# A change to a kernel

A Trainium2 kernel in raw Bass. Each change is traced through the code before it is run; then its result is given, and at the end why.

## The inputs

From the reference program:

~~~python
kernel_name = 'mk_macaron_d1_jaxref_r8_80d7d2'
~~~

The reference program's inputs, by name, type and shape:

~~~text
L0_attn_x: float32 [8, 1024, 128]
L0_attn_Wq: float32 [128, 128]
L0_attn_bq: float32 [128]
L0_attn_Wk: float32 [128, 128]
L0_attn_bk: float32 [128]
L0_attn_Wv: float32 [128, 128]
L0_attn_bv: float32 [128]
L0_attn_Wp: float32 [128, 128]
L0_attn_bp: float32 [128]
L0_ffn_gate_w: float32 [128, 16]
L0_ffn_gate_b: float32 [16]
L0_ffn_w1: float32 [16, 128, 176]
L0_ffn_b1: float32 [16, 176]
L0_ffn_w3: float32 [16, 128, 176]
L0_ffn_b3: float32 [16, 176]
L0_ffn_w2: float32 [16, 176, 128]
L0_ffn_b2: float32 [16, 128]
L0_ffn_sw1: float32 [128, 352]
L0_ffn_sb1: float32 [352]
L0_ffn_sw3: float32 [128, 352]
L0_ffn_sb3: float32 [352]
L0_ffn_sw2: float32 [352, 128]
L0_ffn_sb2: float32 [128]
~~~

## The kernel

This version passes the check below. Parts that the changes do not touch are left out, as marked.

~~~python
from contextlib import ExitStack, contextmanager
import concourse.bass as bass
from concourse import mybir
F32 = mybir.dt.float32
F32R = mybir.dt.float32r
BF16 = mybir.dt.bfloat16
I32 = mybir.dt.int32
U32 = mybir.dt.uint32
ACT = mybir.ActivationFunctionType
ALU = mybir.AluOpType
AX = mybir.AxisListType.X
ds = bass.ds
P = 128
D = 128
HEAD_DIM = 8
E = 16
INTER = 176
UP = 2 * INTER
SH = 352
GROUPS = 8
GT = 8
TILES = GROUPS * GT
TOKENS = TILES * P
K_TOP = 2
SLOT_TILES = TOKENS * K_TOP // P + E
PAIRS = SLOT_TILES // 2
# ... lines 27 to 29 left out
ROW = D + 2
CHUNK = 4
CHUNKS = TILES // CHUNK
FEAT = [(0, 128), (128, 128), (256, 96)]
A0 = 96
A1 = INTER - A0
EPS = 1e-5
RING = 8
SENT_EARLY = 3
REGION = TOKENS + P
# ... lines 40 to 45 left out
def phase(nc):
    sems = []
    def sem(name):
        sems.append(nc.alloc_semaphore(name=name))
# ... lines 50 to 53 left out
def wait(eng, sem, value):
    if not (isinstance(value, int) and value <= 0):
        eng.wait_ge(sem, value)
def build(nc, x, wq, bq, wk, bk, wv, bv, wp, bp, gate_w, gate_b, w1, b1, w3, b3, w2, b2,
          sw1, sb1, sw3, sb3, sw2, sb2, out, xs_dram, ys_dram, resid, x3, xhat_t):
    top = ExitStack()
    with top:
        def sb(name, shape, dt=F32, ctx=top):
            return ctx.enter_context(nc.sbuf_tensor(name, shape, dt))
        def ps(name, shape, ctx, dt=F32):
            return ctx.enter_context(nc.psum_tensor(name, shape, dt))
        def sem(name):
            return top.enter_context(nc.semaphore(name))
        class W:
# ... lines 68 to 77 stand in the diff
        k.bq = sb("bq_s", [P, 1])
# ... lines 79 to 84 stand in the diff
        k.iota_j = sb("iota_j", [P, 2])
        k.region = sb("region", [P, E])
# ... lines 87 to 103 left out
        for n, src in enumerate((x_v, x3_v)):
            with ExitStack() as ctx:
# ... lines 106 to 110 left out
                                     for m in ("rec", "second"))
                r_.slot = [sb(f"slot{n}{q}", [P, TILES], I32, ctx) for q in range(K_TOP)]
# ... lines 113 to 123 stand in the diff
                attention(nc, k, sb, ps, resid_v, ys_v, x3_v)
        rs = sb("rs", [P, GROUPS, GT, D])
        experts(nc, k, sb, ps, 1, xs_dram, ys_dram, (rs, resid_v))
        combine(nc, sb, rs, ys_v, out_v)
# ... lines 128 to 147 stand in the diff
                     for m, b in enumerate((bk, bv))]
        k.staged.append((k.rawa[r:r + 1, 2 * D:].rearrange("a (t n) -> a t n", t=4),
                         bp.rearrange("(a t n) -> a t n", a=1, t=1).to_broadcast([1, 4, D])))
def setup(nc, k, xs_dram, src, xrow, wq, bq, wk, wv, wp, gate_w, gate_b, sb1, sb3):
    with phase(nc) as sem:
# ... lines 153 to 159 left out
        with nc.Block() as block:
# ... lines 161 to 193 left out
                          allow_small_or_imprecise_dtypes=True)
            @block.vector
# ... lines 196 to 202 stand in the diff
                dve.wait_ge(cleared, 1)
                dve.memset(k.onesr[0:33].bitcast(F32), 1.0)
            @block.scalar
            def _(act):
# ... lines 207 to 219 left out
def norm_and_gate(nc, k, sb, ps, n, src, xrow, r_, xs, xt_v, weights):
    with phase(nc) as sem, ExitStack() as ctx:
# ... lines 222 to 224 left out
        mv, ve = sb(f"a{n}_mv", [P, GT, 2], ctx=ctx), sb(f"a{n}_ve", [P, GT], ctx=ctx)
        rs = [sb(f"a{n}_rs{r}", [P, GT], ctx=ctx) for r in range(2)]
        nm = [sb(f"a{n}_nm{r}", [P, GT], ctx=ctx) for r in range(2)]
        lgt, dev, ex = (sb(f"a{n}_{m}", [P, GT, E], ctx=ctx) for m in ("lgt", "dev", "ex"))
# ... lines 229 to 255 stand in the diff
            for g in (-1, 0, 1):
                step(g, g)
            with eng.Fori(0, 2) as i:
                step(2, 2 * i + 2)
                step(3, 2 * i + 3)
            for g in (6, 7, 8, 9):
# ... lines 262 to 295 stand in the diff
                    if s < 0:
                        if weights:
                            sp.wait_ge(zeroed, 1)
                            load_weights(0, 0)
                            for dst, part in k.staged:
                                sp.dma_start(dst, part).then_inc(staged, 16)
# ... lines 302 to 315 left out
            @block.vector
            def _(dve):
# ... lines 318 to 325 stand in the diff
                    front, top2, place_ = s < 7, 1 <= s < 9, s >= 2
                    h1, h2 = ds((g - 1) * GT, GT), ds((g - 2) * GT, GT)
                    if front:
                        dve.wait_ge(in_ready[r], turn(s + 1, g if isinstance(g, int) else g + 1,
                                                      r))
                        dve.sem_inc(passed, 1)
# ... lines 332 to 334 left out
                        last.then_inc(stats, 1)
                    if place_:
                        base = r_.base[s % 2]
                        dve.wait_ge(counted, g - 1)
                        dve.tensor_tensor(
                            place[:], pc[s % 2][:, 0:GT * E].rearrange("p (t e) -> p t e", e=E),
                            base[:].unsqueeze(1).to_broadcast([P, GT, E]), ALU.add
                            ).then_inc(placed, 1)
                        dve.tensor_tensor(r_.base[(s + 1) % 2][:], base[:],
                                          pc[s % 2][:, GT * E:(GT + 1) * E], ALU.add)
                        dve.wait_ge(summed, g - 1)
                        dve.reciprocal(r_.rec[:, h2], ssum[:]).then_inc(recd, 1)
                    if front:
                        dve.wait_ge(stats, g + 2)
                        dve.sem_inc(passed, 1)
                        for t in range(GT):
                            last = dve.bn_aggr(mv[:, t], st[:, t])
                        last.then_inc(aggr, 1)
                    if place_:
                        dve.wait_ge(placed, g - 1)
# ... lines 355 to 358 left out
                    if front:
                        dve.wait_ge(aggr, g + 2)
                        dve.tensor_scalar(ve[:], mv[:, :, 1], EPS, None, ALU.add
                                          ).then_inc(var, 1)
                    if top2:
                        if s == 1:
                            dve.wait_ge(k.gate_in, 32)
                        dve.wait_ge(gate, g)
                        dve.tensor_tensor(
                            lgt[:], pl[(s - 1) % 2][:, 0:GT * E].rearrange("p (t e) -> p t e",
                                                                           e=E),
                            k.gb[:].unsqueeze(1).to_broadcast([P, GT, E]), ALU.add
                            ).then_inc(lg_ready, 1)
                    if place_:
                        dve.wait_ge(picked, g - 1)
# ... lines 374 to 377 left out
                        dve.tensor_scalar(xrow[:, h2, D + 1:D + 2], r_.rec[:, h2].unsqueeze(2),
                                          0.5, None, ALU.mult).then_inc(weighted, 1)
# ... lines 380 to 404 left out
                    if front:
                        dve.wait_ge(rstd, g + 2)
                        dve.scalar_tensor_tensor(nm[r][:], mv[:, :, 0], -1.0, rs[r][:],
                                                 ALU.mult, ALU.mult).then_inc(nmr, 1)
                    if top2:
                        iota = k.iota_e[:].unsqueeze(1).to_broadcast([P, GT, E])
                        dve.wait_ge(idx_ready, g)
                        for q, oh in enumerate(r_.onehot):
                            last = dve.tensor_tensor(
# ... lines 414 to 424 stand in the diff
                                          r_.onehot[1][:, h1], ALU.add).then_inc(masked, 1)
                        dve.wait_ge(ex_ready, g)
                        dve.reduce_sum(ssum[:], ex[:], AX).then_inc(summed, 1)
                    if weights and s == 9:
                        for m, (raw, h, l) in enumerate(k.halves):
                            dve.wait_ge(shi, m + 1)
                            dve.tensor_tensor(l, raw, h.bitcast(F32), ALU.subtract)
                        dve.wait_ge(shi, len(k.halves) + 1)
# ... lines 433 to 436 left out
            def _(pool):
# ... lines 438 to 442 left out
                for g in range(-1, 10):
                    if g < 7:
                        pool.wait_ge(var, g + 2)
                        wait(pool, xh_ready, g)
                        pool.tensor_tensor(rs[(g + 1) % 2][:], ve[:], k.nhalf[:], ALU.pow
# ... lines 448 to 456 stand in the diff
                        pool.wait_ge(kept[g % 2], 16 * (g // 2))
# ... lines 458 to 463 left out
            def _(act):
# ... lines 465 to 467 left out
                def step(s, g):
# ... lines 469 to 480 left out
                    if s < 7:
                        r = (s + 1) % 2
                        act.wait_ge(nmr, g + 2)
                        wait(act, xpose, g)
                        if s >= 1:
                            act.wait_ge(kept[r], turn(s + 1, g if isinstance(g, int) else g + 1,
                                                      r) - 16)
                        act.sem_inc(passed, 1)
                        xg = xrow[:, ds((g + 1) * GT, GT), 0:D]
                        for t in range(GT):
                            last = act.activation(xh[r][:, t], xg[:, t], ACT.Identity,
# ... lines 492 to 505 stand in the diff
                            act.activation(h, raw, ACT.Copy).then_inc(shi, 1)
                        act.activation(k.bkvp[0:33], k.rawa[:], ACT.Copy).then_inc(shi, 1)
# ... lines 508 to 510 left out
            def _(pe):
                def step(s, g):
                    if 0 <= s < 8:
                        r = s % 2
                        if s == 0:
                            pe.wait_ge(k.gate_in, 32)
                        pe.wait_ge(xt_ready, g + 1)
                        wait(pe, lg_ready, g - 1)
                        for t in range(GT):
                            last = pe.matmul(pl[r][:, t * E:(t + 1) * E],
# ... lines 521 to 526 stand in the diff
                        m = r_.mask[:, ds((g - 1) * GT, GT)].rearrange("p t e -> p (t e)")
                        pe.matmul(pc[r][:, 0:GT * E], k.tri[:], m, start=True, stop=False,
                                  skip_group_check=True)
                        for v in range(1, GT + 1):
                            last = pe.matmul(pc[r][:, v * E:(GT + 1) * E], k.onesb[:],
                                             m[:, 0:(GT + 1 - v) * E], start=False, stop=v == GT,
                                             skip_group_check=True)
                        last.then_inc(counted, 1)
                    if s < 7:
                        r = (s + 1) % 2
                        pe.wait_ge(xh_ready, g + 2)
                        wait(pe, xt_ready, g)
# ... lines 539 to 541 left out
                        last.then_inc(xpose, 1)
                steps(pe, step)
def share(nc, k, sb, ps, n, src, xrow, r_, xs, xt_v, resid):
    with phase(nc) as sem, ExitStack() as ctx:
        def t(name, shape, dt=F32):
            return sb(f"r{n}_{name}", shape, dt, ctx)
# ... lines 548 to 550 left out
        which, at = t("which", [P, 2]), t("at", [P, 2])
        words = t("words", [1, WORDS])
        xt_in = [t(f"xt{r}", [P, 512]) for r in range(2)]
        rx = [t(f"rx{r}", [P, CHUNK, D]) for r in range(2)]
        ro = [t(f"ro{r}", [P, CHUNK, D]) for r in range(2)]
# ... lines 556 to 572 stand in the diff
        stored = [sem(f"s{n}_st{r}") for r in range(2)]
        def steps(eng, step, first=-1, after=1):
            for c in range(first, 4):
                step(c, c)
            with eng.Fori(0, 5) as i:
                step(4, 2 * i + 4)
                step(5, 2 * i + 5)
            for c in range(14, CHUNKS + after):
                step(c, c)
        def turn(c, cv, r):
            return 16 * (c // 2 + 1) if isinstance(cv, int) else 8 * (cv - r) + 16
# ... lines 584 to 589 left out
        with nc.Block() as block:
# ... lines 591 to 655 left out
            def _(dve):
# ... lines 657 to 660 left out
                    dve.wait_ge(chain, links[0])
# ... lines 662 to 669 stand in the diff
                link(dve.tensor_scalar(need[:], need[:], 63.5, 1.0 / P, ALU.add, ALU.mult))
                link(dve.tensor_scalar(need[:], need[:], MAGIC, MAGIC, ALU.add, ALU.subtract))
                link(dve.tensor_tensor_scan(ends[:], k.ones_e[:], need[:], 0.0, ALU.mult,
# ... lines 673 to 693 left out
                dve.tensor_copy(k.tile_at[:], p_tab[0:1, 1, 0:SLOT_TILES]).then_inc(tab_done, 1)
                def step(c, cv):
                    for f in range(3):
                        m, mv = 3 * c + f, 3 * cv + f
                        if 0 <= c < CHUNKS:
# ... lines 699 to 714 stand in the diff
                            dve.tensor_tensor(xtl[r][:], xt_in[r][:], xth[r][:].bitcast(F32),
# ... lines 716 to 736 stand in the diff
                act.activation(wtop[:], r_.second[:], ACT.Exp).then_inc(exp2, 1)
                def step(c, cv):
                    for f in range(3):
                        m, mv = 3 * c + f, 3 * cv + f
                        if 0 <= c < CHUNKS:
                            w = FEAT[f][1]
                            act.wait_ge(up_h, mv + 1)
# ... lines 744 to 755 stand in the diff
                                                          else cv + 1, r))
                            wait(act, up, 3 * cv)
                            act.activation(xth[r][:], xt_in[r][:], ACT.Copy).then_inc(hi, 1)
                steps(act, step)
            @block.tensor
            def _(pe):
                def step(c, cv):
                    for f in range(3):
                        m, mv = 3 * c + f, 3 * cv + f
                        if 0 <= c < CHUNKS:
# ... lines 766 to 769 left out
                            for g in range(2):
                                wait(pe, (silu, aa)[g], mv - 1)
                                cols = slice(g * SH + o, g * SH + o + w)
                                parts = ((k.sw13h, xth), (k.sw13h, xtl), (k.sw13l, xth))
                                for q, (w_, x_) in enumerate(parts):
                                    last = pe.matmul(p_hg[(2 * m + g) % 4][0:w], w_[:, cols],
                                                     x_[r][:], start=q == 0, stop=q == 2)
                                last.then_inc((up_h, up)[g], 1)
# ... lines 778 to 795 stand in the diff
                    pe.matmul(p_tab[0:1, m, 0:P], col[:, 0:1], k.ident[:], start=True, stop=True)
                    last = pe.matmul(p_tab[0:1, m, P:SLOT_TILES], col[:, 1:2],
# ... lines 798 to 801 left out
def experts(nc, k, sb, ps, n, xs, ys, beside=None):
    with phase(nc) as sem, ExitStack() as ctx:
        xin = [sb(f"e{n}_x{r}", [P, 2, ROW], ctx=ctx) for r in range(RING)]
        y = [sb(f"e{n}_y{r}", [P, 2, D], ctx=ctx) for r in range(RING)]
        xth = [sb(f"e{n}_xth{r}", [P, 2 * P], F32R, ctx) for r in range(2)]
# ... lines 807 to 821 stand in the diff
        sent = [sem(f"e{n}_sent{r}") for r in range(RING)]
        rows = xs.rearrange("(j p) c -> p j c", p=P)
        LOOPED = (PAIRS - RING) // RING
        TAIL = HEAD + RING * LOOPED
        def steps(eng, step, last):
            for j in range(-1, HEAD):
                step(j, j)
            with eng.Fori(0, LOOPED) as i:
                for u in range(RING):
                    step(HEAD + u, RING * i + (HEAD + u))
            for j in range(TAIL, last):
                step(j, j)
        with nc.Block() as block:
# ... lines 835 to 857 left out
            def _(pool):
# ... lines 859 to 867 left out
                for r in range(RING):
                    pool.wait_ge(sent[r], 32 * (PAIRS // RING))
# ... lines 870 to 901 stand in the diff
            def _(act):
                def step(j, jv):
                    if j < PAIRS - 1:
# ... lines 905 to 911 stand in the diff
                        wait(act, aa, jv - 1)
                        act.activation(sil[r][:], p_u[r][:, :, 0:INTER], ACT.Silu
                                       ).then_inc(silu, 1)
                    if 1 <= j < PAIRS + 1:
# ... lines 916 to 931 stand in the diff
                def load_experts(first, pairs):
                    expert.clear()
                    _, got = nc.values_load_multi_w_load_instructions(
# ... lines 935 to 941 left out
                def step(j, jv):
                    if j < PAIRS - 1:
# ... lines 944 to 951 left out
                        last.then_inc(xpose, 1)
                    if 0 <= j < PAIRS:
                        r = j % 2
                        pe.wait_ge(xlo, jv + 1)
                        wait(pe, aa, jv - 1)
                        for t in range(2):
# ... lines 958 to 965 stand in the diff
                        last.then_inc(up, 1)
# ... lines 967 to 973 stand in the diff
                                last = pe.transpose(p_a[0:A0, q * P:(q + 1) * P],
                                                    a[r][:, t, o:o + A0], k.ident[:])
# ... lines 976 to 993 stand in the diff
                    step(j, j)
# ... lines 995 to 1010 left out
        st, mv = sb("t_st", [P, GT, 6], ctx=ctx), sb("t_mv", [P, GT, 2], ctx=ctx)
# ... lines 1012 to 1024 left out
        def steps(eng, step):
            for g in (-2, -1, 0, 1):
                step(g, g)
            with eng.Fori(0, 2) as i:
                step(2, 2 * i + 2)
                step(3, 2 * i + 3)
            for g in (6, 7, 8):
                step(g, g)
# ... lines 1033 to 1047 left out
                    sp.dma_start(group(x3, gv), tiles(gv)).then_inc(s["stored"], 16)
# ... lines 1049 to 1102 left out
                        dve.sem_inc(s["passed"], 1)
# ... lines 1104 to 1115 left out
                        dve.sem_inc(s["passed"], 1)
# ... lines 1117 to 1238 left out
        half, ysum, stored = sem("c_half"), sem("c_ysum"), sem("c_stored")
# ... lines 1240 to 1264 left out
def kernel(**inputs):
# ... lines 1266 to 1270 left out
    for name in INS:
        a = np.ascontiguousarray(inputs["L0_" + name])
        arrays["in_" + name] = a
        args.append(nc.dram_tensor("in_" + name, a.shape, mybir.dt.from_np(a.dtype),
                                   kind="ExternalInput").ap())
    shape = [GROUPS, GT * P, D]
    args.append(nc.dram_tensor("out", shape, F32, kind="ExternalOutput").ap())
    xs = nc.dram_tensor("xs", [XS_ROWS, ROW], F32).ap()
# ... lines 1279 to 1285 left out
~~~

## The check

Each version is built for the chip and then run in the instruction-level simulator with its race detector on. The run must end, and the outputs must be finite and agree with the reference within bounds. A version can fail by a data race, a semaphore race, a deadlock, NaN or inf, wrong values, a read of memory that it has not written, or a refusal by the build. The simulator fills memory that was never written with NaN and refuses most reads of bytes that still belong to an earlier tile.

## Change 1, to the kernel above

~~~diff
--- before.py
+++ after.py
@@ -68,10 +68,9 @@
             pass
         k = W()
         k.w13h, k.w13l = sb("w13h", [P, E * UP], F32R), sb("w13l", [P, E * UP], F32R)
-        k.w2hl = sb("w2hl", [A0 + 1, 2, E, 2 * D], F32R)
-        k.b13 = sb("b13", [P, E * UP], F32R)
+        k.w2 = sb("w2", [A0 + 1, 2, E, D])
         k.sw13h, k.sw13l = sb("sw13h", [P, 2 * SH], F32R), sb("sw13l", [P, 2 * SH], F32R)
-        k.sw2hl = sb("sw2hl", [P, 3, 2 * D], F32R)
+        k.sw2 = sb("sw2", [P, 3, D])
         k.sb13 = sb("sb13", [P, 2, 3])
         k.wq, k.wkv, k.wp = sb("wq_s", [P, D]), sb("wkv_s", [P, 2 * D]), sb("wp_s", [P, D])
         k.bkvp = sb("bkvp", [P, 6 * D], F32R)
@@ -79,6 +78,7 @@
         k.gw, k.gb = sb("gw_s", [P, E]), sb("gb_s", [P, E])
         k.ident = sb("ident", [P, P])
         k.onesr = sb("onesr", [P, P], F32R)
+        k.minus_mean, k.part = sb("minus_mean", [P, P]), sb("part", [P, P])
         k.tri, k.onesb = sb("tri", [P, P], BF16), sb("onesb", [P, P], BF16)
         k.blockdiag = sb("blockdiag", [P, P])
         k.iota_e, k.ones_e = sb("iota_e", [P, E]), sb("ones_e", [P, E])
@@ -113,11 +113,11 @@
                 r_.base = [sb(f"base{n}{q}", [P, E], ctx=ctx) for q in range(2)]
                 with ExitStack() as staging:
                     if n == 0:
-                        stage_weights(k, sb, staging, bk, bv, bp, sw1, sw3, sw2, sb2)
+                        stage_weights(k, sb, staging, bk, bv, bp, sw1, sw3, sw2, sb2, w2, b2)
                         setup(nc, k, xs_dram, src, xrow, wq, bq, wk, wv, wp, gate_w, gate_b,
                               sb1, sb3)
                     norm_and_gate(nc, k, sb, ps, n, src, xrow, r_, xs_dram, xt_v,
-                                  (w1, b1, w3, b3, w2, b2) if n == 0 else None)
+                                  (w1, b1, w3, b3) if n == 0 else None)
                 share(nc, k, sb, ps, n, src, xrow, r_, xs_dram, xt_v, resid_v)
             if n == 0:
                 experts(nc, k, sb, ps, n, xs_dram, ys_dram)
@@ -128,20 +128,20 @@
 def load_group(eng, src, xrow, g, done):
     eng.dma_start(xrow[:, ds(g * GT, GT), 0:D],
                   src[:, ds(g, 1)].rearrange("p b i d -> p (b i) d")).then_inc(done, 16)
-def stage_weights(k, sb, ctx, bk, bv, bp, sw1, sw3, sw2, sb2):
+def stage_weights(k, sb, ctx, bk, bv, bp, sw1, sw3, sw2, sb2, w2, b2):
     raws13 = sb("raws13", [P, 2 * SH], ctx=ctx)
-    raws2 = sb("raws2", [P, 3, D], ctx=ctx)
     k.rawa = sb("rawa", [33, 6 * D], ctx=ctx)
     k.halves = [
         (raws13[:], k.sw13h[:], k.sw13l[:]),
-        (raws2[:, 0:2], k.sw2hl[:, 0:2, 0:D], k.sw2hl[:, 0:2, D:2 * D]),
-        (raws2[0:97, 2], k.sw2hl[0:97, 2, 0:D], k.sw2hl[0:97, 2, D:2 * D]),
     ]
     k.staged = [
         (raws13[:, 0:SH], sw1), (raws13[:, SH:2 * SH], sw3),
-        (raws2[:, 0:2], sw2[0:256, :].rearrange("(c p) d -> p c d", p=P)),
-        (raws2[0:96, 2], sw2[256:SH, :]),
-        (raws2[96:97, 2], sb2.rearrange("(a n) -> a n", a=1)),
+        (k.sw2[:, 0:2], sw2[0:256, :].rearrange("(c p) d -> p c d", p=P)),
+        (k.sw2[0:96, 2], sw2[256:SH, :]),
+        (k.sw2[96:97, 2], sb2.rearrange("(a n) -> a n", a=1)),
+        (k.w2[0:A0, 0], w2[:, 0:A0, :].rearrange("e k d -> k e d")),
+        (k.w2[2 * A0 - INTER:A0, 1], w2[:, A0:INTER, :].rearrange("e k d -> k e d")),
+        (k.w2[A0:A0 + 1, 0], b2.rearrange("(a e) d -> a e d", a=1)),
     ]
     for r in (0, 32):
         k.staged += [(k.rawa[r:r + 1, m * D:(m + 1) * D], b.rearrange("(a n) -> a n", a=1))
@@ -196,7 +196,8 @@
             def _(dve):
                 dve.memset(k.rawa[:], 0.0)
                 dve.memset(k.onesr[:].bitcast(F32), 0.0).then_inc(cleared, 1)
-                dve.memset(k.b13[:].bitcast(F32), 0.0)
+                dve.memset(k.minus_mean[:], -1.0 / D)
+                dve.memset(k.part[:], 1.0 / D)
                 dve.memset(k.bkvp[:].bitcast(F32), 0.0)
                 for d in range(WORD):
                     dve.memset(k.digits[:, d:d + 1], float(E ** d))
@@ -229,27 +230,27 @@
         m8, i8 = sb(f"a{n}_m8", [P, GT, 8], ctx=ctx), sb(f"a{n}_i8", [P, GT, 8], U32, ctx)
         idx = sb(f"a{n}_idx", [P, GT, 2], ctx=ctx)
         pt = [ps(f"a{n}_pt{r}", [P, GT * P], ctx) for r in range(2)]
-        pl = [ps(f"a{n}_pl{r}", [P, 512], ctx) for r in range(2)]
-        pc = [ps(f"a{n}_pc{r}", [P, 512], ctx) for r in range(2)]
+        plc = [ps(f"a{n}_plc{r}", [P, 2, 256], ctx) for r in range(2)]
+        pl, pc = ([p[:, h] for p in plc] for h in range(2))
         ssum = sb(f"a{n}_ssum", [P, GT], ctx=ctx)
         place = sb(f"a{n}_place", [P, GT, E], ctx=ctx)
         prod = [sb(f"a{n}_prod{q}", [P, GT, E], ctx=ctx) for q in range(K_TOP)]
         at = sb(f"a{n}_at", [P, K_TOP, GT], ctx=ctx)
         if weights:
-            w1, b1, w3, b3, w2, b2 = weights
+            w1, b1, w3, b3 = weights
             raw13 = [sb(f"raw13{r}", [P, 2, UP], ctx=ctx) for r in range(2)]
-            raw2 = [sb(f"raw2{r}", [A0 + 1, 2, 2, D], ctx=ctx) for r in range(2)]
-            rawb = [sb(f"rawb{r}", [33, 2, UP], ctx=ctx) for r in range(2)]
+            rawb = [sb(f"rawb{r}", [P, 2, UP], ctx=ctx) for r in range(2)]
+            pw = ps("pw", [P, 2, 512], ctx)
         in_ready = k.first_in if n == 0 else [sem(f"a{n}_in{r}") for r in range(2)]
         kept = [sem(f"a{n}_kept{r}") for r in range(2)]
         xt_kept = [sem(f"a{n}_xtkept{r}") for r in range(2)]
         w_in = [sem(f"a{n}_win{r}") for r in range(2)]
         names = ("stats", "aggr", "var", "rstd", "nmr", "passed", "xh", "xpose", "xt", "gate",
                  "lgr", "maxed", "found", "idxr", "onehots", "devr", "exr", "summed", "whi",
-                 "blo", "wlo", "zeroed", "masked", "staged", "shi", "counted", "placed",
+                 "wmean", "wsum", "wlo", "zeroed", "masked", "staged", "shi", "counted", "placed",
                  "picked", "at", "slots", "recd", "weighted", "payload", "sent")
         (stats, aggr, var, rstd, nmr, passed, xh_ready, xpose, xt_ready, gate, lg_ready, maxed,
-         found, idx_ready, onehots, dev_ready, ex_ready, summed, whi, blo, wlo, zeroed, masked,
+         found, idx_ready, onehots, dev_ready, ex_ready, summed, whi, wmean, wsum, wlo, zeroed, masked,
          staged, shi, counted, placed, picked, at_ready, slots, recd, weighted, payload, sent) = (
             sem(f"a{n}_{s}") for s in names)
         def steps(eng, step):
@@ -262,34 +263,23 @@
                 step(g, g)
         def turn(s, g, r):
             return 16 * (s // 2 + 1) if isinstance(g, int) else 8 * (g - r) + 16
-        def wslices(r, g):
-            es = ds(2 * g, 2)
+        def wslice(r, g):
             w13h, w13l = (w[:, ds(2 * g * UP, 2 * UP)] for w in (k.w13h, k.w13l))
-            out = [(raw13[r][:].rearrange("p e n -> p (e n)"), w13h, w13l)]
-            for c, rows in ((0, A0 + 1), (1, A0)):
-                out.append((raw2[r][0:rows, c], k.w2hl[0:rows, c, es, 0:D],
-                            k.w2hl[0:rows, c, es, D:2 * D]))
-            return out
+            return raw13[r][:].rearrange("p e n -> p (e n)"), w13h, w13l
         with nc.Block() as block:
             @block.sync
             def _(sp):
                 def load_weights(s, g):
                     r, es = s % 2, ds(2 * g, 2)
-                    wait(sp, blo, g - 1)
+                    wait(sp, wmean, g - 1)
                     wait(sp, wlo, g - 1)
                     parts = [
                         (raw13[r][:, :, 0:INTER], w1[es].rearrange("e d n -> d e n")),
                         (raw13[r][:, :, INTER:UP], w3[es].rearrange("e d n -> d e n")),
-                        (raw2[r][0:A0, 0], w2[es, 0:A0, :].rearrange("e k d -> k e d")),
-                        (raw2[r][2 * A0 - INTER:A0, 1],
-                         w2[es, A0:INTER, :].rearrange("e k d -> k e d")),
-                        (raw2[r][A0:A0 + 1, 0], b2[es].rearrange("(a e) d -> a e d", a=1))]
-                    for row in (0, 32):
-                        parts += [
-                            (rawb[r][row:row + 1, :, 0:INTER],
-                             b1[es].rearrange("(a e) n -> a e n", a=1)),
-                            (rawb[r][row:row + 1, :, INTER:UP],
-                             b3[es].rearrange("(a e) n -> a e n", a=1))]
+                        (rawb[r][0:1, :, 0:INTER],
+                         b1[es].rearrange("(a e) n -> a e n", a=1)),
+                        (rawb[r][0:1, :, INTER:UP],
+                         b3[es].rearrange("(a e) n -> a e n", a=1))]
                     for dst, part in parts:
                         sp.dma_start(dst, part).then_inc(w_in[r], 16)
                 def step(s, g):
@@ -318,8 +308,7 @@
                 if weights:
                     for r in range(2):
                         dve.memset(rawb[r][:], 0.0)
-                        last = dve.memset(raw2[r][0:32, 1], 0.0)
-                    last.then_inc(zeroed, 1)
+                    dve.memset(k.w2[0:32, 1], 0.0).then_inc(zeroed, 1)
                 dve.tensor_copy(r_.base[0][:], k.region[:])
                 def step(s, g):
                     r = (s + 1) % 2
@@ -414,11 +403,10 @@
                                 oh[:, h1], iota, idx[:, :, q:q + 1].to_broadcast([P, GT, E]),
                                 ALU.is_equal)
                         last.then_inc(onehots, 1)
-                    if weights and top2:
-                        dve.wait_ge(whi, g)
-                        b = k.b13[32:33, ds((g - 1) * 2 * UP, 2 * UP)]
-                        dve.tensor_tensor(b, rawb[(s - 1) % 2][32:33].rearrange(
-                            "p e n -> p (e n)"), b.bitcast(F32), ALU.subtract).then_inc(blo, 1)
+                    if weights and 0 <= s < 8:
+                        dve.wait_ge(wmean, g + 1)
+                        dve.tensor_tensor(raw13[s % 2][:], raw13[s % 2][:], pw[:, :, 0:UP],
+                                          ALU.add).then_inc(wsum, 1)
                     if top2:
                         dve.wait_ge(onehots, g)
                         dve.tensor_tensor(r_.mask[:, h1], r_.onehot[0][:, h1],
@@ -448,9 +436,8 @@
                                            ).then_inc(rstd, 1)
                     if weights and 1 <= g < 9:
                         pool.wait_ge(whi, g)
-                        for raw, h, l in wslices((g - 1) % 2, g - 1):
-                            last = pool.tensor_tensor(l, raw, h.bitcast(F32), ALU.subtract)
-                        last.then_inc(wlo, 1)
+                        raw, h, l = wslice((g - 1) % 2, g - 1)
+                        pool.tensor_tensor(l, raw, h.bitcast(F32), ALU.subtract).then_inc(wlo, 1)
                     if 2 <= g < 9:
                         pool.wait_ge(slots, g - 1)
                         pool.wait_ge(weighted, g - 1)
@@ -492,14 +479,9 @@
                                                   bias=nm[r][:, t:t + 1], scale=rs[r][:, t:t + 1])
                         last.then_inc(xh_ready, 1)
                     if weights and 0 <= s < 8:
-                        r = s % 2
-                        act.wait_ge(w_in[r], 9 * turn(s, g, r))
-                        act.sem_inc(passed, 1)
-                        for raw, h, _l in wslices(r, g):
-                            act.activation(h, raw, ACT.Copy)
-                        act.activation(k.b13[0:33, ds(2 * g * UP, 2 * UP)],
-                                       rawb[r][:].rearrange("p e n -> p (e n)"), ACT.Copy
-                                       ).then_inc(whi, 1)
+                        act.wait_ge(wsum, g + 1)
+                        raw, h, _l = wslice(s % 2, g)
+                        act.activation(h, raw, ACT.Copy).then_inc(whi, 1)
                     if weights and s == 9:
                         act.wait_ge(staged, 16 * len(k.staged))
                         for raw, h, _l in k.halves:
@@ -521,6 +503,15 @@
                                              xt[r][:, t * P:(t + 1) * P], k.gw[:], start=True,
                                              stop=True)
                         last.then_inc(gate, 1)
+                    if weights and 0 <= s < 8:
+                        pe.wait_ge(w_in[s % 2], 4 * turn(s, g, s % 2))
+                        wait(pe, wsum, g)
+                        for e in range(2):
+                            pe.matmul(pw[:, e, 0:UP], k.minus_mean[:], raw13[s % 2][:, e],
+                                      start=True, stop=False)
+                            last = pe.matmul(pw[:, e, 0:UP], k.part[:], rawb[s % 2][:, e],
+                                             start=False, stop=True)
+                        last.then_inc(wmean, 1)
                     if 1 <= s < 9:
                         r = (s - 1) % 2
                         pe.wait_ge(masked, g)
@@ -556,17 +547,16 @@
         xth = [t(f"xth{r}", [P, 512], F32R) for r in range(2)]
         xtl = [t(f"xtl{r}", [P, 512], F32R) for r in range(2)]
         sil = [t(f"sil{r}", [P, 512]) for r in range(2)]
-        act_f = [t(f"actf{r}", [P, 512]) for r in range(2)]
-        ah, al = (t(s, [P, 3, 512], F32R) for s in ("ah", "al"))
+        gated = [t(f"gated{r}", [P, 3, 512]) for r in range(2)]
         p_hg = [ps(f"r{n}_phg{r}", [P, 512], ctx) for r in range(4)]
-        p_z = [ps(f"r{n}_pz{r}", [P, 2, 512], ctx) for r in range(2)]
-        p_tab = p_z[1]
+        p_z = [ps(f"r{n}_pz{r}", [P, 512], ctx) for r in range(2)]
+        p_tab = ps(f"r{n}_ptab", [P, 2, 512], ctx)
         names = ("chain", "w_ready", "payload", "sent0", "sent1", "exp2", "tab_in", "tab_mm",
                  "tab_done", "padded", "passed")
         (chain, w_ready, payload, sent0, sent1, exp2, tab_in, tab_mm, tab_done, padded, passed) = (
             sem(f"r{n}_{s}") for s in names)
-        names = ("hi", "lo", "up_h", "up", "silu", "aa", "ahi", "alo", "down", "outr", "outh")
-        (hi, lo, up_h, up, silu, aa, ahi, alo, down, outr, outh) = (
+        names = ("hi", "lo", "up_h", "up", "silu", "aa", "down", "outr")
+        (hi, lo, up_h, up, silu, aa, down, outr) = (
             sem(f"s{n}_{s}") for s in names)
         in_ready = [sem(f"s{n}_in{r}") for r in range(2)]
         rx_ready = [sem(f"s{n}_rx{r}") for r in range(2)]
@@ -662,8 +652,8 @@
                 dve.wait_ge(exp2, 1)
                 dve.scalar_tensor_tensor(wsec[:], r_.rec[:], 0.5, wtop[:], ALU.mult, ALU.mult
                                          ).then_inc(w_ready, 1)
-                dve.memset(ah[96:97, 2].bitcast(F32), 1.0)
-                dve.memset(al[96:97, 2].bitcast(F32), 0.0)
+                for r in range(2):
+                    dve.memset(gated[r][96:97, 2], 1.0)
                 full = r_.base[GROUPS % 2]
                 dve.tensor_copy(k.pad_at[:], full[0:1, :])
                 link(dve.tensor_tensor(need[:], full[:], k.region[:], ALU.subtract))
@@ -699,16 +689,11 @@
                             w = FEAT[f][1]
                             dve.wait_ge(silu, mv + 1)
                             dve.wait_ge(up, mv + 1)
-                            wait(dve, alo, mv - 1)
+                            wait(dve, down, mv - 5)
                             dve.scalar_tensor_tensor(
-                                act_f[m % 2][0:w], p_hg[(2 * m + 1) % 4][0:w],
-                                k.sb13[0:w, 1, f:f + 1], sil[m % 2][0:w], ALU.add, ALU.mult).then_inc(aa, 1)
-                        if 1 <= m <= 3 * CHUNKS:
-                            g, w = (f - 1) % 3, FEAT[(f - 1) % 3][1]
-                            dve.wait_ge(ahi, mv)
-                            dve.tensor_tensor(al[0:w, g], act_f[(m - 1) % 2][0:w],
-                                              ah[0:w, g].bitcast(F32), ALU.subtract
-                                              ).then_inc(alo, 1)
+                                gated[c % 2][0:w, f], p_hg[(2 * m + 1) % 4][0:w],
+                                k.sb13[0:w, 1, f:f + 1], sil[m % 2][0:w], ALU.add, ALU.mult
+                                ).then_inc(aa, 1)
                         if f == 1 and c < CHUNKS - 1:
                             r = (c + 1) % 2
                             dve.wait_ge(hi, cv + 2)
@@ -716,21 +701,15 @@
                                               ALU.subtract).then_inc(lo, 1)
                         if f == 2 and 1 <= c <= CHUNKS:
                             r = (c - 1) % 2
-                            z = p_z[r][:].rearrange("p a (i n) -> p (a i) n", n=2 * D)
                             dve.wait_ge(down, 3 * cv)
                             dve.wait_ge(rx_ready[r], turn(c - 1, cv if isinstance(cv, int)
                                                           else cv - 1, r))
-                            dve.scalar_tensor_tensor(rx[r][:], z[:, :, 0:D], 0.5, rx[r][:],
-                                                     ALU.mult, ALU.add).then_inc(outh, 1)
-                        if f == 0 and c >= 2:
-                            r = c % 2
-                            z = p_z[r][:].rearrange("p a (i n) -> p (a i) n", n=2 * D)
-                            dve.wait_ge(outh, cv - 1)
-                            if c >= 4:
-                                dve.wait_ge(stored[r], turn(c - 2, cv if isinstance(cv, int)
-                                                            else cv - 2, r) - 16)
-                            dve.scalar_tensor_tensor(ro[r][:], z[:, :, D:2 * D], 0.5, rx[r][:],
-                                                     ALU.mult, ALU.add).then_inc(outr, 1)
+                            if c >= 3:
+                                dve.wait_ge(stored[r], turn(c - 1, cv if isinstance(cv, int)
+                                                            else cv - 1, r) - 16)
+                            dve.scalar_tensor_tensor(
+                                ro[r][:], p_z[r][:].rearrange("p (i n) -> p i n", n=D), 0.5,
+                                rx[r][:], ALU.mult, ALU.add).then_inc(outr, 1)
                 steps(dve, step, after=2)
             @block.scalar
             def _(act):
@@ -744,12 +723,6 @@
                             wait(act, aa, mv - 1)
                             act.activation(sil[m % 2][0:w], p_hg[2 * m % 4][0:w], ACT.Silu,
                                            bias=k.sb13[0:w, 0, f:f + 1]).then_inc(silu, 1)
-                        if 1 <= m <= 3 * CHUNKS:
-                            g, w = (f - 1) % 3, FEAT[(f - 1) % 3][1]
-                            act.wait_ge(aa, mv)
-                            wait(act, down, mv - 3)
-                            act.activation(ah[0:w, g], act_f[(m - 1) % 2][0:w], ACT.Copy
-                                           ).then_inc(ahi, 1)
                         if f == 1 and c < CHUNKS - 1:
                             r = (c + 1) % 2
                             act.wait_ge(in_ready[r], turn(c + 1, cv if isinstance(cv, int)
@@ -778,18 +751,15 @@
                         if 2 <= m <= 3 * CHUNKS + 1:
                             g = (f - 2) % 3
                             w = 97 if g == 2 else P
-                            pe.wait_ge(alo, mv - 1)
+                            r = (m - 2) // 3 % 2
+                            pe.wait_ge(aa, mv - 1)
                             if g == 0:
-                                wait(pe, outr, cv - 1)
+                                wait(pe, outr, cv - 2)
                             for q in range(CHUNK):
                                 tok = slice(q * P, (q + 1) * P)
-                                z, o = p_z[(m - 2) // 3 % 2][:, q // 2], (q % 2) * 2 * D
-                                pe.matmul(z[:, o:o + 2 * D], ah[0:w, g, tok], k.sw2hl[0:w, g],
-                                          start=g == 0 and q % 2 == 0, stop=False,
-                                          skip_group_check=True)
-                                last = pe.matmul(z[:, o:o + D], al[0:w, g, tok],
-                                                 k.sw2hl[0:w, g, 0:D], start=False, stop=g == 2,
-                                                 skip_group_check=True)
+                                last = pe.matmul(p_z[r][:, tok], gated[r][0:w, g, tok],
+                                                 k.sw2[0:w, g], start=g == 0 and q == 0,
+                                                 stop=g == 2, skip_group_check=True)
                             last.then_inc(down, 1)
                 pe.wait_ge(tab_in, 1)
                 for m, col in enumerate((which, at)):
@@ -807,15 +777,14 @@
         xtl = [sb(f"e{n}_xtl{r}", [P, 2 * P], F32R, ctx) for r in range(2)]
         sil = [sb(f"e{n}_sil{r}", [P, 2, INTER], ctx=ctx) for r in range(2)]
         a = [sb(f"e{n}_a{r}", [P, 2, INTER], ctx=ctx) for r in range(2)]
-        ah = [sb(f"e{n}_ah{r}", [A0 + 1, 512], F32R, ctx) for r in range(2)]
-        al = [sb(f"e{n}_al{r}", [A0 + 1, 512], F32R, ctx) for r in range(2)]
+        at = [sb(f"e{n}_at{r}", [A0 + 1, 512], ctx=ctx) for r in range(2)]
         p_x = ps(f"e{n}_px", [P, 512], ctx)
         p_u = [ps(f"e{n}_pu{r}", [P, 2, 512], ctx) for r in range(2)]
         p_a = ps(f"e{n}_pa", [P, 512], ctx)
-        p_y = ps(f"e{n}_py", [P, 512], ctx)
-        names = ("xpose", "xhi", "xlo", "up", "silu", "aa", "apose", "ahi", "alo", "down", "yhi",
-                 "yy", "passed")
-        (xpose, xhi, xlo, up, silu, aa, apose, ahi, alo, down, yhi, yy, passed) = (
+        p_y = [ps(f"e{n}_py{r}", [P, 512], ctx) for r in range(2)]
+        names = ("xpose", "xhi", "xlo", "up", "silu", "aa", "apose", "turned", "down", "yy",
+                 "passed")
+        (xpose, xhi, xlo, up, silu, aa, apose, turned, down, yy, passed) = (
             sem(f"e{n}_{s}") for s in names)
         brought = sem(f"e{n}_brought")
         x_in = [sem(f"e{n}_in{r}") for r in range(RING)]
@@ -870,32 +839,28 @@
             @block.vector
             def _(dve):
                 for r in range(2):
-                    dve.memset(ah[r][A0:A0 + 1].bitcast(F32), 1.0)
-                    dve.memset(al[r][A0:A0 + 1].bitcast(F32), 0.0)
+                    dve.memset(at[r][A0:A0 + 1], 1.0)
                 def step(j, jv):
                     if j < PAIRS - 1:
                         r = (j + 1) % 2
                         dve.wait_ge(xhi, jv + 2)
-                        dve.tensor_tensor(xtl[r][:], p_x[:, 0:2 * P], xth[r][:].bitcast(F32),
-                                          ALU.subtract).then_inc(xlo, 1)
+                        dve.scalar_tensor_tensor(xtl[r][:], p_x[:, 0:2 * P], 1.0,
+                                                 xth[r][:].bitcast(F32), ALU.add, ALU.subtract
+                                                 ).then_inc(xlo, 1)
                     if 0 <= j < PAIRS:
                         r = j % 2
                         dve.wait_ge(silu, jv + 1)
                         wait(dve, apose, jv - 1)
                         dve.tensor_tensor(a[r][:], p_u[r][:, :, INTER:UP], sil[r][:], ALU.mult
                                           ).then_inc(aa, 1)
-                    if 1 <= j < PAIRS + 1:
-                        r = (j - 1) % 2
-                        dve.wait_ge(ahi, jv)
-                        dve.tensor_tensor(al[r][0:A0], p_a[0:A0], ah[r][0:A0].bitcast(F32),
-                                          ALU.subtract).then_inc(alo, 1)
                     if 2 <= j:
                         s = (j - 2) % RING
-                        dve.wait_ge(yhi, jv - 1)
+                        dve.wait_ge(down, jv - 1)
+                        dve.sem_inc(passed, 1)
                         for t in range(2):
-                            last = dve.scalar_tensor_tensor(
-                                y[s][:, t], p_y[:, t * 2 * D + D:(t + 1) * 2 * D],
-                                xin[s][:, t, D + 1:D + 2], y[s][:, t], ALU.mult, ALU.add)
+                            last = dve.tensor_scalar(
+                                y[s][:, t], p_y[j % 2][:, t * D:(t + 1) * D],
+                                xin[s][:, t, D + 1:D + 2], None, ALU.mult)
                         last.then_inc(yy, 1)
                 steps(dve, step, PAIRS + 2)
             @block.scalar
@@ -905,7 +870,8 @@
                         r = (j + 1) % 2
                         act.wait_ge(xpose, jv + 2)
                         wait(act, up, jv)
-                        act.activation(xth[r][:], p_x[:, 0:2 * P], ACT.Copy).then_inc(xhi, 1)
+                        act.activation(xth[r][:], p_x[:, 0:2 * P], ACT.Copy, bias=1.0
+                                       ).then_inc(xhi, 1)
                     if 0 <= j < PAIRS:
                         r = j % 2
                         act.wait_ge(up, jv + 1)
@@ -916,16 +882,8 @@
                         r = (j - 1) % 2
                         act.wait_ge(apose, jv)
                         wait(act, down, jv - 2)
-                        act.activation(ah[r][0:A0], p_a[0:A0], ACT.Copy).then_inc(ahi, 1)
-                    if 2 <= j:
-                        s = (j - 2) % RING
-                        act.wait_ge(down, jv - 1)
-                        for t in range(2):
-                            last = act.activation(
-                                y[s][:, t], p_y[:, t * 2 * D:t * 2 * D + D], ACT.Copy,
-                                scale=xin[s][:, t, D + 1:D + 2])
-                        last.then_inc(yhi, 1)
-                steps(act, step, PAIRS + 2)
+                        act.activation(at[r][0:A0], p_a[0:A0], ACT.Copy).then_inc(turned, 1)
+                steps(act, step, PAIRS + 1)
             @block.tensor
             def _(pe):
                 expert = {}
@@ -958,8 +916,7 @@
                             cols = ds(expert[j][t] * UP, UP)
                             tok = slice(t * P, (t + 1) * P)
                             o = p_u[r][:, t, 0:UP]
-                            pe.matmul(o, k.onesr[:], k.b13[:, cols], start=True, stop=False)
-                            pe.matmul(o, xth[r][:, tok], k.w13h[:, cols], start=False, stop=False)
+                            pe.matmul(o, xth[r][:, tok], k.w13h[:, cols], start=True, stop=False)
                             pe.matmul(o, xth[r][:, tok], k.w13l[:, cols], start=False, stop=False)
                             last = pe.matmul(o, xtl[r][:, tok], k.w13h[:, cols], start=False,
                                              stop=True)
@@ -967,7 +924,7 @@
                     if 1 <= j < PAIRS + 1:
                         r = (j - 1) % 2
                         pe.wait_ge(aa, jv)
-                        wait(pe, alo, jv - 1)
+                        wait(pe, turned, jv - 1)
                         for t in range(2):
                             for c, o in enumerate((0, A1)):
                                 q = 2 * t + c
@@ -976,18 +933,16 @@
                         last.then_inc(apose, 1)
                     if 2 <= j:
                         r = j % 2
-                        pe.wait_ge(alo, jv - 1)
-                        wait(pe, yy, jv - 2)
+                        pe.wait_ge(turned, jv - 1)
+                        wait(pe, yy, jv - 3)
                         for t in range(2):
                             for c, rows_ in enumerate((A0 + 1, A0)):
                                 q = slice((2 * t + c) * P, (2 * t + c + 1) * P)
-                                w2 = k.w2hl[0:rows_, c, ds(expert[j - 2][t], 1)].rearrange(
+                                w2 = k.w2[0:rows_, c, ds(expert[j - 2][t], 1)].rearrange(
                                     "p e n -> p (e n)")
-                                o = t * 2 * D
-                                pe.matmul(p_y[:, o:o + 2 * D], ah[r][0:rows_, q], w2,
-                                          start=c == 0, stop=False, skip_group_check=True)
-                                last = pe.matmul(p_y[:, o:o + D], al[r][0:rows_, q], w2[:, 0:D],
-                                                 start=False, stop=c == 1, skip_group_check=True)
+                                last = pe.matmul(p_y[r][:, t * D:(t + 1) * D], at[r][0:rows_, q],
+                                                 w2, start=c == 0, stop=c == 1,
+                                                 skip_group_check=True)
                         last.then_inc(down, 1)
                 load_experts(0, list(range(HEAD)))
                 for j in range(-1, HEAD):
~~~

### Trace

1. The diff, hunk by hunk.
- Globals: `w2hl`, `b13`, `sw2hl` give way to fp32 `w2`, `sw2`; new `minus_mean`, `part`.
- `stage_weights` gains `w2`, `b2`; `k.staged` DMAs straight into `k.sw2`, `k.w2`.
- `setup`: VectorE memsets `minus_mean`, `part`.
- `norm_and_gate` PSUM: `pl`, `pc` become halves of `plc[r]`; new `pw`; `rawb` has 128 partitions; `blo` becomes `wmean`, `wsum`.
- `load_weights`: four DMAs, waits on `wmean`, `wlo`.
- VectorE: memset of `k.w2[0:32, 1]` increments `zeroed`; `raw13 += pw`.
- GpSimd and ScalarE: one weight slice; ScalarE waits on `wsum`.
- TensorE: new matmuls into `pw`.
- `share`: `gated` replaces `act_f`, `ah`, `al`; one-bank `p_z`; separate `p_tab`.
- `experts`: `at` replaces `ah`, `al`; two `p_y`; `+1` on `xth`; bias matmul removed; `turned`.

2. PSUM space. `norm_and_gate`: `pt` 1024 fp32, 2×2 banks; `plc` 2×256×4 = 2048 bytes, 2×1; `pw` 2; total 8. `share`: 4+2+2 = 8. `experts`: 1+4+1+2 = 8. All fit.

3. `plc` puts `pl[r]` (columns 0–255) and `pc[r]` (256–511) in one bank; the old code gave each its own bank. The Trainium skill, "PSUM — Partial Sum Buffer", states that two engines on one bank and quadrant at once collide, even at disjoint columns. Do TensorE writes and VectorE reads now meet in one bank?
TensorE step s writes `pl[s % 2]` after `xt_ready >= g + 1` and `lg_ready >= g - 1`. It then writes `pc[(s - 1) % 2]` after `masked >= g`.
VectorE step s reads `pc[s % 2]` twice after `counted >= g - 1`, then `pl[(s - 1) % 2]` after `gate >= g`.

4. Pairs, by bank.
- TensorE `pc[(s-1)%2]` against VectorE's `pl[(s-1)%2]` read in step s: `masked >= g` comes from later in that VectorE step. The read waited for `gate`, and `masked` depends on it through the top-2 chain. Ordered.
- TensorE step s−1 writes `pc[s%2]`, and VectorE reads it after `counted >= g - 1`. Ordered.
- TensorE step s writes `pl[s%2]` while VectorE step s reads `pc[s%2]`, same bank. At s = 2, bank `plc[0]`: TensorE needs `lg_ready >= 1` (VectorE step 1) and `xt_ready >= 3`. VectorE needs `counted >= 1`, from TensorE step 1, so both sides become free after TensorE step 1's count matmuls.

5. Does `xt_ready >= 3` reach VectorE step 2? The increment of `xt_ready` is left out (lines 469–480). The printed chain: `xt_ready` 3 follows `xpose` 3, from TensorE step 1, which waits `xh_ready >= 3`. That comes from ScalarE step 1 after `nmr >= 3`, from VectorE step 1. Every printed link lies in step 1, and VectorE's `placed` increment is awaited only by VectorE in the printed lines. No printed wait holds the eight gate matmuls of step 2 behind the two `pc[0]` reads. The same gap stands at s = 3 (bank 1, `lg_ready >= 2`) through s = 7 (`lg_ready >= 6`). At s = 8 and 9 `pl` is not written. This is an unordered TensorE write against a VectorE read in one bank, all four quadrants.

6. Written-bits in `plc`. The `start=True` gate matmul clears bits over the bank but leaves data. The `pc` group runs contiguously on TensorE, with no other start in its bank between. Values hold, so the fault is the ordering alone.

7. Weight pipeline. `w_in[r]` gains 4×16 = 64 per load: `4 * turn(0,0,0)` = 64, s = 2 gives 128, s = 7 gives 256. These agree.
`pw`: TensorE step g waits `wsum >= g`, the add of step g−1; VectorE waits `wmean >= g + 1`. Each `pw[:, e, 0:352]` is one bank.
Load g = 2 waits `wmean >= 1` (reads of `raw13[0]`, `rawb[0]`) and `wlo >= 1`, which follows `whi` 1 and `wsum` 1, so the slot is free.
A cycle? VectorE step s waits for `wmean` s+1. TensorE reaches it after the step-s gate, which of VectorE needs only step s−1 work by step 5's chain. No deadlock.

8. First writes. `rawb` rows 1–127 are zeroed by the memsets. `zeroed` now rides on the `k.w2[0:32, 1]` memset that follows them on the same FIFO queue, and `sp.wait_ge(zeroed, 1)` precedes `load_weights(0, 0)` and the staged DMAs. The staged write to `k.w2[16:96, 1]` overlaps memset rows 16–31, closed by that same wait. `k.w2[0:97, 0]` and `[0:96, 1]` are fully written. `k.sw2[0:97, 2]` is written and read with w = 97. `minus_mean` and `part` are written in `setup`'s own block. ScalarE's `staged >= 16 * len(k.staged)` follows the list length.

9. Arithmetic. `pw[i, n]` = −mean(W[:, n]) + b[n]/128, so W′ = W − mean + b/128. With x+1: x·W − mean·Σx + b·Σx/128 + ΣW − 128·mean + b = x·W + b when Σx = 0. That holds for a normalised row; what fills `xin` is left out. `xtl` = (x+1) − `xth` keeps the split consistent. `ACT.Copy` with `bias=1.0` may meet special operand handling; the printed lines do not decide that.

10. `share`. `gated[c%2][f]` at m waits `down >= m - 5`. The down matmul at index m′ reads feature m′−2 and brings `down` to m′−1. The previous occupant, feature m−6, is read at m′ = m−4, giving `down` = m−5, which matches: m = 6 needs 1, m = 47 needs 42.
TensorE waits `aa >= m′ - 1`, the count after feature m′−2.
`p_z`: g = 0 occurs at f = 2, chunk c, and waits `outr >= c - 2`, which covers chunks up to c−3 only. Is chunk c−2's read covered? At m′ = 3c+2, `aa >= 3c + 1` comes from VectorE step (c, 0). That is queued after step (c−1, 2), which reads `p_z` of chunk c−2, so FIFO order covers it loosely. `start` only on g = 0, q = 0 clears the bank once, and the columns are disjoint. The `stored` wait at c = 3 is `turn(2) - 16` = 16, the store of chunk 0.

11. `experts`. `at[r]` for pair j−1 waits `down >= j - 2`, which covers pair j−3. `p_a` waits `turned >= j - 1`. `p_y[j%2]` for pair j−2 waits `yy >= j - 3`, covering pair j−4. VectorE waits `down >= j - 1`. In `p_y`, t = 0's group finishes before t = 1's start clears the bits. The old first write to `y[s]` waited only on `down`, and the new one keeps that wait. fp32 `at` meets fp32 `w2`, the same dtype on both operands.

12. Weighing. Steps 3–5 give an unordered TensorE write and VectorE read in bank `plc[0]`, first at s = 2 of the first `norm_and_gate`, before `share` or `experts` run. The thin `p_z` ordering and the Copy bias are lesser doubts. The forecast is a PSUM bank race.

Verdict before the run: it fails with a data race (chance of passing: 22 in 100).

### Result

The version failed with a data race.

~~~text
PsumBankConflict: PSUM bank conflict (core 0): PE WRITE(a0_plc0) and the earlier DVE READ(a0_plc0) both use PSUM bank 4, partitions 0-31, and nothing orders them: the earlier instruction is DVE instruction #104 and engine PE is only synchronized with DVE instructions through #93.
Prior Instruction I-468 : DVE TensorTensor out=[dt.float32@base01_set:[[16, 128], [1, 16]]] in=[dt.float32@base00_set:[[16, 128], [1, 16]], dt.float32@a0_plc0_set+384:[[512, 128], [1, 16]]] op=AluOpType.add 
Current Instruction I-1424 :  PE Matmult wait:S[a0_lgr]>=R[PE_tmp_1421] out=[dt.float32@a0_plc0_set:[[512, 128], [1, 16]]] in=[dt.float32@gw_s_set:[[16, 128], [1, 16]], dt.float32@a0_xt0_set:[[1024, 128], [1, 128]]] start_tensor_calc=True stop_tensor_calc=True tile_size=(128, 128) tile_position=(0, 0) 
~~~

## Trying a fix

Step 5 found this. DVE #104 reads `a0_plc0` at element 384, 256 + GT*E, so it is the `base` add after `placed`; PE is synchronized with DVE only through #93. `recd`, incremented after both `pc` reads, must hold the gate matmuls.

~~~diff
--- before.py
+++ after.py
@@ -499,4 +499,5 @@
                         pe.wait_ge(xt_ready, g + 1)
                         wait(pe, lg_ready, g - 1)
+                        wait(pe, recd, g - 1)
                         for t in range(GT):
                             last = pe.matmul(pl[r][:, t * E:(t + 1) * E],
~~~

At step s, `recd >= g - 1` comes from VectorE step s, behind both `pc[s % 2]` reads. Its reciprocal precedes that step's `wmean` wait and needs only `counted` and `summed` of step s-1, so no printed cycle forms. `masked` already orders the other shared-bank pair. The later phases have not run: the `p_z` reuse is covered by `aa` on the VectorE queue, while the values with the Copy bias remain a doubt. Chance of passing: 77 in 100.

The patched version passed the check.

The run confirms that ordering the gate matmuls behind `recd` clears the conflict, and the check passed to its end; the patched version was not run on a chip. It cures the fault and keeps the shared banks. It gives up overlap of those matmuls with VectorE's `pc` reads and reciprocal. "Must" is too strong: a new semaphore on the `base` add would do. "Needs only" is false: `dve.wait_ge(in_ready[r], ...)` stands ahead of the reciprocal when `s < 7`.

## Why change 1 failed

The rule comes from the Trainium skill, "PSUM — Partial Sum Buffer": two engines must be ordered per bank and quadrant, even at disjoint columns. Before the change, the same lines and waits were safe because `pl[r]` and `pc[r]` were separate `[P, 512]` tensors, one bank each. On a chip, an overlap in time would raise `PSUM_COLLISION`, status 1004, and can corrupt the values read.

The trace in hindsight. Steps 3 to 5 decided it. Step 5 rested on the left-out increment of `xt_ready`, and the message settles that no such link reaches the read. Step 7's no-deadlock argument leaned on the gate needing of VectorE only the work of step s-1. In the patched version the gate also needs part of VectorE's step s, but that part is queued ahead of the `wmean` wait, and the run ended. The `p_z` wait `outr >= c - 2` is short by one chunk by itself; `aa >= 3c + 1` closes it, since VectorE queues that increment behind the read of chunk c-2. `ACT.Copy` with `bias=1.0` stands unchanged in the patched version, and the check accepts it. What fills `xin`, on which step 9 rests, is not printed.

To carry over. When two PSUM buffers are packed into one bank to save space, pair every access to one half with every access to the other half by a different engine (TensorE, VectorE or ScalarE) in the same quadrant, reads included, and find the chain of waits that orders each pair. Waits written for separate banks may cover only a buffer's own reuse.
